# A change to a kernel

A Trainium2 kernel in raw Bass. Each change is traced through the code before it is run; then its result is given, and at the end why.

## The kernel

This version passes the check below. Parts that the changes do not touch are left out, as marked.

~~~python
from contextlib import ExitStack
from collections import namedtuple
import concourse.bass as bass
import numpy as np
from concourse import mybir
ALU = mybir.AluOpType
ACT = mybir.ActivationFunctionType
AX_X = mybir.AxisListType.X
F32 = mybir.dt.float32
BF16 = mybir.dt.bfloat16
I32 = mybir.dt.int32
P = 128
D = 128
S = 64
H = 16
HD = D // H
TG = 4
GT = TG * P
SG = GT // S
LANES = 2
INV = 5
BANK = 512
# ... lines 23 to 31 left out
OneHot = namedtuple("OneHot", "top index hot")
class Chain:
    def __init__(self, eng, sem, i=None, per=0):
        self.eng, self.sem, self.i, self.per, self.n = eng, sem, i, per, 0
# ... lines 36 to 39 left out
    def wait(self, n=None):
        n = self.n if n is None else n
        self.eng.wait_ge(self.sem, n if self.i is None else self.per * self.i + n)
    def close(self):
        assert self.i is None or self.per == self.n, f"a round has {self.n} steps, not {self.per}"
def wait(eng, sem, value):
    if not isinstance(value, int) or value > 0:
        eng.wait_ge(sem, value)
def settle(eng, k):
    eng.sem_inc(k.settled, 1)
def pipeline(eng, count, parts, unroll=2, behind=2):
# ... lines 51 to 54 left out
        for lag, part in parts:
# ... lines 56 to 69 left out
def upto(value, most):
    return min(value, most) if isinstance(value, int) else value
# ... lines 72 to 86 left out
def layernorm(dve, k, h, g):
    for j in range(TG):
        t = TG * g + j
        last = dve.tensor_scalar(h[:, j, :], k.x[:, t, :], k.mv[:, t, 0:1], k.rstd[:, bass.ds(t, 1)],
                                 ALU.subtract, ALU.mult)
    return last
# ... lines 93 to 103 left out
        last = dve.bn_aggr(k.mvn[:, u, j, :], k.bn6[:, u, j, :])
# ... lines 105 to 123 left out
    chain = Chain(dve, s.stats_chain, g, tiles)
# ... lines 125 to 129 left out
        last = dve.bn_aggr(k.mvn[:, par, j, :], k.bn6[:, par, j, :])
# ... lines 131 to 147 left out
def four_transposes(pe, k, out, src):
    for j in range(TG):
        last = pe.transpose(out[:, P * j:P * j + P], src[:, j, :], k.ident[:, :])
    return last
# ... lines 152 to 158 left out
        block = ctx.enter_context(nc.Block())
        @block.sync
        def _(sp):
            x = k.dram["x"].rearrange("(t p) c -> p t c", p=P)
            for n in range(PIECES):
                sp.dma_start(k.x[:, TP * n:TP * n + TP, :], x[:, TP * n:TP * n + TP, :]).then_inc(loaded[n], 16)
            sp.dma_start(k.consts[:, :], k.dram["consts"]).then_inc(s.consts, 16)
        @block.gpsimd
        def _(pool):
            pool.memset(k.pad[:, :], 0.0).then_inc(k.started, 1)
# ... lines 169 to 190 left out
        def sb(name, shape, dt=F32):
            return ctx.enter_context(nc.sbuf_tensor(f"l0a_{name}", shape, dt))
# ... lines 193 to 197 left out
        ctxT = sb("ctxT", [P, LANES, GT])
        h = sb("h", [P, LANES, TG, D])
        hT = sb("hT", [P, LANES, GT])
# ... lines 201 to 209 left out
        ps = k.psum
        block = ctx.enter_context(nc.Block())
# ... lines 212 to 275 left out
        def _(pool):
            new_x_pool(pool, k, s, k.NG)
# ... lines 278 to 356 left out
def phase_l0_ffn(nc, k):
    d = k.dram
    FC = F0 // P
    with ExitStack() as ctx:
        def sb(name, shape, dt=F32):
            return ctx.enter_context(nc.sbuf_tensor(f"l0f_{name}", shape, dt))
# ... lines 363 to 376 left out
        qT = sb("qT", [P, 2, GT], BF16)
# ... lines 378 to 381 left out
        half = sb("half", [P, TG])
        zero_cols = 2048
        zero = sb("zero", [P, zero_cols])
        ps = k.psum
        psb = [p.bitcast(BF16) for p in ps]
        block = ctx.enter_context(nc.Block())
# ... lines 388 to 533 left out
def attention_core(nc, k, name, r, softmax_scale, wo_name, mask=None, bo=None):
    assert k.NT % TG == 0
    with ExitStack() as ctx:
        def sb(n, shape, dt=F32):
            return ctx.enter_context(nc.sbuf_tensor(f"{name}_{n}", shape, dt))
        s = sems(nc, ctx, name, "biased xn_ready stats_chain stats_ready mv_copied weights cleared q_ready v_ready score_psum max_ready "
                 "centred exp_ready pT_psum pT_ready o_psum rec_ready o_ready y_psum")
        wo = sb("wo", [P, D])
        orow = sb("orow", [P, D])
        kbd = sb("kbd", [P, 2, 2, 4, S])
        qT = sb("qT", [P, 2, P])
        vbd = sb("vbd", [P, 2, 2, H // 2, 32])
        top = sb("top", [P, 16])
# ... lines 547 to 550 left out
        ps = k.psum
        block = ctx.enter_context(nc.Block())
        scores = k.banks[:, 0:4, 0:4 * S].rearrange("p a (b n) -> p a b n", n=S)
        oT_psum, sum_psum = ps[6][:, 0:P], ps[6][:, P:2 * P]
        y_psum = ps[7].rearrange("p (t c) -> p t c", c=D)
        @block.sync
        def _(sp):
            sp.dma_start(wo[:, :], k.dram[wo_name]).then_inc(s.weights, 16)
            sp.dma_start(orow[:, :], k.dram[bo or "zero_row"]).then_inc(s.weights, 16)
# ... lines 560 to 590 left out
            def copy_mv(t, j):
                if j == TG - 1:
                    pool.wait_ge(s.stats_ready, t + 1)
                    settle(pool, k)
                    pool.tensor_copy(k.mv[:, bass.ds(t - TG + 1, TG), :], k.mvn[:, 0]).then_inc(s.mv_copied, TG)
            pipeline(pool, k.NT, [(5, copy_mv), (2, add_bias), (0, prepare), (2, prepare_v)], unroll=TG)
        @block.tensor
        def _(pe):
# ... lines 599 to 615 left out
            def turn(t, j):
# ... lines 617 to 623 left out
            def weigh(t, j):
# ... lines 625 to 632 left out
                for b in range(2):
                    for a in range(4):
                        for e in range(2):
                            last = pe.matmul(oT_psum[32 * a:32 * a + 32, S * b:S * b + S], vbd[:, par, b, 2 * a + e, :],
                                             pT[:, par, 2 * a + e, S * b:S * b + S], start=(e == 0), stop=(e == 1),
                                             skip_group_check=True)
                last.then_inc(s.o_psum, 1)
            def project(t, j):
                pe.wait_ge(s.o_ready, t + 1)
                if j == 0:
                    wait(pe, s.xn_ready, t)
                pe.matmul(y_psum[:, j, :], oT[:, j % 2], wo[:, :], start=True, stop=True).then_inc(s.y_psum, 1)
            pipeline(pe, k.NT, [(1, score), (2, turn), (4, project), (3, weigh)], unroll=TG)
        @block.scalar
        def _(act):
            def copy_pT(t, j):
                act.wait_ge(s.pT_psum, t + 1)
                wait(act, s.o_psum, t - 1)
                act.copy(pT[:, j % 2].rearrange("p a n -> p (a n)"), k.banks[:, 4:6, :].rearrange("p a n -> p (a n)")).then_inc(s.pT_ready, 1)
            def exp(t, j):
                act.wait_ge(s.centred, t + 1)
                all_heads = prob[:, j % 2].rearrange("p a n -> p (a n)")
                act.activation(all_heads, all_heads, ACT.Exp, scale=softmax_scale).then_inc(s.exp_ready, 1)
            pipeline(act, k.NT, [(2, copy_pT), (1, exp)], unroll=TG)
        @block.vector
        def _(dve):
            dve.wait_ge(s.weights, 16 * 2)
            def centre(t, j):
                par = j % 2
                dve.wait_ge(s.score_psum, t + 1)
                dve.tensor_reduce(top[:, :].rearrange("p (a b) -> p a b", a=4), scores, AX_X, ALU.max).then_inc(s.max_ready, 1)
# ... lines 664 to 668 left out
            def normalise(t, j):
                par = j % 2
                dve.wait_ge(s.o_psum, t + 1)
# ... lines 672 to 674 left out
                dve.tensor_tensor(oT[:, par], oT_psum, rec[:, :], ALU.mult).then_inc(s.o_ready, 1)
            def new_x(t, j):
# ... lines 677 to 696 left out
def residents(nc, k, ctx, name, segments=None):
    return Residents(
        qT=ctx.enter_context(nc.sbuf_tensor(f"{name}_qT", [P, k.NT * P], F32)),
        kT=ctx.enter_context(nc.sbuf_tensor(f"{name}_kT", [P, k.NT * P], F32)),
        v2=ctx.enter_context(nc.sbuf_tensor(f"{name}_v2", [P, 2 * k.NT, D // 2], F32)),
        segments=segments and ctx.enter_context(nc.sbuf_tensor(f"{name}_segments", [P, k.NT], F32)))
def store_v2(dve, k, r, g):
    for p in range(2):
        half = slice(64 * p, 64 * p + 64)
        out = r.v2[half, bass.ds(SG * g, SG), :].rearrange("k q (j n) -> k q j n", n=HD)
        psum = k.banks[half, 6:8, :].rearrange("k b (q j n) -> k (b q) j n", j=HD, n=2 * HD)[:, :, :, HD * p:HD * p + HD]
        last = dve.tensor_scalar(out, psum, 0.0, None, ALU.add)
    return last
CORE_SEMS = ("weights x_read biased xn_ready stats_chain stats_ready mv_copied q_ready k_ready v_ready score_psum max_ready "
# ... lines 711 to 724 stand in the diff
        self.rec = sb("rec", [P, P])
        self.oT = sb("oT", [P, 2, P])
        ps = k.psum
        self.score_banks = (ps[0], ps[1])
        self.scores = k.banks[:, 0:2, :].rearrange("p a (h n) -> p (a h) n", n=S)
        self.pT_banks = (ps[2], ps[3])
        self.oT_psum, self.sum_psum = ps[4][:, 0:P], ps[4][:, P:2 * P]
        self.y_psum = ps[5].rearrange("p (t c) -> p t c", c=D)
    def clear_v(self, pool, done):
        pool.memset(self.vbd[:, :, :, :, :].rearrange("p a b c d -> p (a b c d)"), 0.0).then_inc(done, 1)
    def score(self, pe, t, r, mask=None):
        s, j, u = self.s, r % TG, r // TG
        pe.wait_ge(s.q_ready, t - j + TG)
        pe.wait_ge(s.k_ready, t - j + TG)
        wait(pe, s.centred, t)
        if mask is not None:
            for a in range(2):
# ... lines 742 to 747 stand in the diff
                keys = slice(P * j + S * b, P * j + S * b + S)
                last = pe.matmul(self.score_banks[a][S * b:S * b + S, :], self.qT[rows, u, keys], self.kbd[rows, u, :, keys],
                                 start=mask is None, stop=True, skip_group_check=True)
        last.then_inc(s.score_psum, 1)
    def turn(self, pe, t, r):
        s = self.s
        pe.wait_ge(s.exp_ready, t + 1)
        wait(pe, s.pT_ready, t)
# ... lines 756 to 759 left out
    def weigh(self, pe, t, r):
        s, j, u = self.s, r % TG, r // TG
        pe.wait_ge(s.pT_ready, t + 1)
        pe.wait_ge(s.v_ready, t - j + TG)
        wait(pe, s.o_ready, t)
        for a in range(4):
            for e in range(2):
                pe.matmul(self.sum_psum[32 * a:32 * a + 32, :], self.k.pairsum[:, 32 * e:32 * e + 32], self.pT[:, r % 2, 2 * a + e, :],
                          start=(e == 0), stop=(e == 1), skip_group_check=True)
# ... lines 769 to 775 stand in the diff
    def project(self, pe, t, r):
        s, j = self.s, r % TG
        pe.wait_ge(s.o_ready, t + 1)
        if j == 0:
            wait(pe, s.xn_ready, t)
        pe.matmul(self.y_psum[:, j, :], self.oT[:, r % 2], self.wo[:, :], start=True, stop=True).then_inc(s.y_psum, 1)
    def exp(self, act, t, r):
        s = self.s
        act.wait_ge(s.centred, t + 1)
        all_heads = self.prob[:, r % 2].rearrange("p a n -> p (a n)")
        act.activation(all_heads, all_heads, ACT.Exp, scale=self.scale).then_inc(s.exp_ready, 1)
    def copy_pT(self, act, t, r):
        s = self.s
        act.wait_ge(s.pT_psum, t + 1)
        wait(act, s.o_psum, t - 1)
        act.copy(self.pT[:, r % 2].rearrange("p a n -> p (a n)"), self.k.banks[:, 2:4, :].rearrange("p a n -> p (a n)"))\
            .then_inc(s.pT_ready, 1)
    def centre(self, dve, t, r):
        s = self.s
        dve.wait_ge(s.score_psum, t + 1)
        dve.tensor_reduce(self.top[:, :], self.scores, AX_X, ALU.max).then_inc(s.max_ready, 1)
# ... lines 797 to 800 left out
    def normalise(self, dve, t, r):
        s = self.s
        dve.wait_ge(s.o_psum, t + 1)
# ... lines 804 to 806 left out
        dve.tensor_tensor(self.oT[:, r % 2], self.oT_psum, self.rec[:, :], ALU.mult).then_inc(s.o_ready, 1)
    def new_x(self, dve, t, r):
# ... lines 809 to 813 left out
        chain = Chain(dve, s.stats_chain, tile, 1)
# ... lines 815 to 835 left out
    def copy_mv(self, pool, t, r):
# ... lines 837 to 841 left out
    def v_slots(self, u, p):
        half = slice(64 * p, 64 * p + 64)
        return self.vbd[half, u].rearrange("k q (a e) (f n) -> k (q a) (e f) n", e=2, f=2)[:, :, 0:4:3, HD * p:HD * p + HD]
def phase_l1_attention(nc, k):
    with ExitStack() as ctx:
        def sb(name, shape, dt=F32):
            return ctx.enter_context(nc.sbuf_tensor(f"l1a_{name}", shape, dt))
        s = sems(nc, ctx, "l1a", CORE_SEMS + "var_ready std_ready rstd_ready bk_ready cleared ctx_loaded hT_psum hT_ready q_psum k_psum v_psum row_psum row_ready")
        orow = sb("orow", [P, D])
        core = AttentionCore(nc, k, ctx, s, "l1a", float(HD) ** -0.5, orow[:, :])
# ... lines 852 to 855 left out
        ctxT = sb("ctxT", [P, 2, GT])
        h = sb("h", [P, TG, D])
        hT = sb("hT", [P, GT])
        hq_bank, k_bank = k.psum[6], k.psum[7]
        WEIGHTS = 16 * 8
        block = ctx.enter_context(nc.Block())
# ... lines 862 to 869 left out
            def load(g, u):
                wait(sp, s.v_psum, TG * (g - 1))
                wait(sp, s.ctx_loaded, 16 * g)
                sp.dma_start(ctxT[:, u, :], k.dram["ctxT"][:, bass.ds(g * GT, GT)]).then_inc(s.ctx_loaded, 16)
            pipeline(sp, k.NG, [(0, load)])
        @block.gpsimd
        def _(pool):
            core.clear_v(pool, s.cleared)
            pool.wait_ge(s.row_ready, 1)
            pipeline(pool, k.NT, [(8, lambda t, r: core.copy_mv(pool, t, r)), (1, lambda t, r: core.add_bias(pool, t, r))],
                     unroll=RING, behind=8)
# ... lines 881 to 964 left out
    shape = [P, z.shape[1], z.shape[2]]
# ... lines 966 to 971 left out
def weave(eng, count, deepest, step, unroll=2, behind=2):
# ... lines 973 to 984 left out
def phase_l1_ffn(nc, k):
    E = 16
# ... lines 987 to 989 left out
    with ExitStack() as ctx:
        def sb(name, shape, dt=F32):
            return ctx.enter_context(nc.sbuf_tensor(f"l1f_{name}", shape, dt))
# ... lines 993 to 1002 left out
        hT = sb("hT", [P, 2, GT])
# ... lines 1004 to 1011 left out
        qT = sb("qT", [P, GT])
        kT = sb("kT", [P, GT])
# ... lines 1014 to 1020 left out
        ps = k.psum
        h_bank, att_bank, rw_bank, y_bank, q_bank, k_bank, v_bank, out_bank = ps
        block = ctx.enter_context(nc.Block())
# ... lines 1024 to 1041 left out
        def _(pool):
            pipeline(pool, k.NG, [(2, lambda g, m: xb_pool(pool, k, s, g, m)),
                                  (3, lambda g, m: x_copy_pool(pool, k, s, g, m))])
# ... lines 1045 to 1050 left out
            def turn(g):
                pe.wait_ge(s.h_ready, g + 1)
                wait(pe, s.rw_ready, g)
                four_transposes(pe, k, h_bank, h).then_inc(s.hT_psum, 1)
# ... lines 1055 to 1130 left out
            def copy_hT(g, m):
                act.wait_ge(s.hT_psum, g + 1)
                wait(act, s.xe_ready, E * (g - 1))
                act.copy(hT[:, m, :], h_bank).then_inc(s.hT_ready, 1)
# ... lines 1135 to 1149 left out
            def exp(g):
                act.wait_ge(s.c_ready, g + 1)
                act.activation(prob[:, :, :], prob[:, :, :], ACT.Exp, scale=float(D) ** -0.5).then_inc(s.exp_ready, 1)
            def copy_pT(g):
                act.wait_ge(s.pT_psum, g + 1)
                act.copy(pT[:, :, :].rearrange("p t n -> p (t n)"), att_bank).then_inc(s.pT_ready, 1)
# ... lines 1156 to 1181 left out
        def _(dve):
# ... lines 1183 to 1201 left out
            def norm(g):
                wait(dve, s.hT_psum, g)
                layernorm(dve, k, h, g).then_inc(s.h_ready, 1)
            def gate(g, chain, part):
# ... lines 1206 to 1227 left out
                elif part == 5:
# ... lines 1229 to 1233 left out
                    dve.tensor_tensor(rw[:, :, 0:E], shifted, wide(rec), ALU.mult).then_inc(s.rw_ready, 1)
                    chain.close()
            def weigh_x(g, m, e):
                if e % EC == 0:
                    dve.wait_ge(rwb_loaded[e // EC], 16 * (g + 1))
                if e == 0:
                    dve.wait_ge(s.hT_ready, g + 1)
                wait(dve, s.qkv_psum, E * g + e - NB + 1)
                dve.tensor_tensor(xe[:, e % NB, :], hT[:, m, :], rwb[:, m, e, :], ALU.mult).then_inc(s.xe_ready, 1)
# ... lines 1243 to 1247 left out
            def centre(g):
                dve.wait_ge(s.score_psum, g + 1)
                sc = att_bank.rearrange("p (t n) -> p t n", n=P)
                dve.tensor_reduce(c1[:, 0, :], sc, AX_X, ALU.max).then_inc(s.c_chain, 1)
# ... lines 1252 to 1255 left out
            def normalise(g):
                dve.wait_ge(s.exp_ready, g + 1)
                dve.tensor_reduce(c1[:, 1, :], prob[:, :, :], AX_X, ALU.add).then_inc(s.c_chain, 1)
# ... lines 1259 to 1263 left out
            def new_x(g, m):
                dve.wait_ge(s.yt_psum, g + 1)
                def add(xn):
                    dve.tensor_tensor(xn, k.xb[:, m], y_bank.rearrange("p (t c) -> p t c", c=D), ALU.add).then_inc(s.xn_ready, 1)
                x_update_dve(dve, k, s, g, m, add)
            def step(n, m, live):
                chain = Chain(dve, s.g_chain, n, 24)
                for e in range(E):
# ... lines 1272 to 1275 left out
                    if e == 5 and live(3):
                        new_x(n - 3, m(3))
                    if e == 7 and live(2):
                        centre(n - 2)
                    if e == 9 and live(2):
                        normalise(n - 2)
                    if 8 <= e <= 13 and live(0):
                        gate(n, chain, e - 8)
                if live(2):
# ... lines 1285 to 1416 stand in the diff
TWO_PI_LOW = 2 * np.pi - 6.28125
def l3_projections(nc, k, r):
    NP = k.NT + 1
    with ExitStack() as ctx:
        def sb(name, shape, dt=F32):
            return ctx.enter_context(nc.sbuf_tensor(f"l3p_{name}", shape, dt))
        s = sems(nc, ctx, "l3p", "var_ready std_ready rstd_ready weights t_chain angles_ready trig_ready table_ready ctx_loaded "
                 "h_ready hT_psum hT_ready q_psum q_chain q_roped qT_psum q_stored k_psum k_chain k_roped kT_psum k_stored v_psum v_stored")
        wq = sb("wq", [P, 2 * D])
# ... lines 1426 to 1433 left out
        ctxT = sb("ctxT", [P, 2, GT])
        ctx2 = sb("ctx2", [P, 2, SG, 2, S])
        h = sb("h", [P, TG, D])
        hT = sb("hT", [P, 2, GT])
        part = sb("part", [P, TG, D])
        qr = sb("qr", [P, TG, D])
        kr = sb("kr", [P, TG, D])
        ps = k.psum
        block = ctx.enter_context(nc.Block())
        @block.sync
        def _(sp):
            for dst, name in ((wq, "L3_xattn_Wq2"), (wk, "L3_xattn_Wk2"), (wv, "L3_xattn_Wv"), (posi, "positions"), (segi, "segments")):
                sp.dma_start(dst[:, :], k.dram[name]).then_inc(s.weights, 16)
            def load(g, m):
                wait(sp, s.v_psum, g - 1)
                wait(sp, s.ctx_loaded, 48 * g)
                group = k.dram["ctxT"][:, bass.ds(g * GT, GT)]
                sp.dma_start(ctxT[:, m, :], group).then_inc(s.ctx_loaded, 16)
                for copy in range(2):
                    sp.dma_start(ctx2[:, m, :, copy, :], group.rearrange("c (q n) -> c q n", n=S)).then_inc(s.ctx_loaded, 16)
            pipeline(sp, k.NG, [(0, load)])
        @block.tensor
        def _(pe):
            pe.wait_ge(s.weights, 16 * 5)
            def turn(g, m):
                pe.wait_ge(s.h_ready, g + 1)
                wait(pe, s.hT_ready, g)
                wait(pe, s.q_stored, g - 2)
                four_transposes(pe, k, ps[0], h).then_inc(s.hT_psum, 1)
# ... lines 1463 to 1467 left out
            def project(g, m):
                pe.wait_ge(s.ctx_loaded, 48 * (g + 1))
                wait(pe, s.k_roped, g)
                both(4, ctxT[:, m], wk).then_inc(s.k_psum, 1)
# ... lines 1472 to 1489 left out
        def _(act):
# ... lines 1491 to 1494 left out
            def copy_hT(g, m):
                act.wait_ge(s.hT_psum, g + 1)
                wait(act, s.q_psum, g - 1)
                act.copy(hT[:, m, :], ps[0]).then_inc(s.hT_ready, 1)
            def store_k(g, m):
                act.wait_ge(s.kT_psum, g + 1)
                settle(act, k)
                act.copy(r.kT[:, bass.ds(GT * g, GT)], ps[1]).then_inc(s.k_stored, 1)
            def store_q(g, m):
                act.wait_ge(s.qT_psum, g + 1)
                settle(act, k)
                act.copy(r.qT[:, bass.ds(GT * g, GT)], ps[0]).then_inc(s.q_stored, 1)
# ... lines 1507 to 1534 left out
            def norm(g, m):
                wait(dve, s.hT_psum, g)
                layernorm(dve, k, h, g).then_inc(s.h_ready, 1)
# ... lines 1538 to 1563 left out
            def store_v(g, m):
                dve.wait_ge(s.v_psum, g + 1)
                store_v2(dve, k, r, g).then_inc(s.v_stored, 1)
# ... lines 1567 to 1572 left out
        block = ctx.enter_context(nc.Block())
# ... lines 1574 to 1589 left out
        def copy(pool, t, par, used):
            wait(pool, used, t - 1)
            settle(pool, k)
            pool.tensor_copy(mask_b[:, par], masks[:, bass.ds(t, 1), :]).then_inc(ready, 1)
# ... lines 1594 to 1599 left out
def phase_l3_ffn(nc, k):
    FC = F0 // P
    with ExitStack() as ctx:
        def sb(name, shape, dt=F32):
            return ctx.enter_context(nc.sbuf_tensor(f"l3f_{name}", shape, dt))
        w = namedtuple("L3Ffn", "in_T win wout scale b_in b_out most inv hidden")(
            in_T=sb("in_T", [P, FC, D]), win=sb("win", [P, FC, P], BF16), wout=sb("wout", [P, FC, D]),
            scale=sb("scale", [P, 4, FC]), b_in=sb("b_in", [P, FC]), b_out=sb("b_out", [P, D]),
# ... lines 1608 to 1619 left out
def l3_ffn_scales(nc, k, w):
    FC = F0 // P
# ... lines 1622 to 1624 left out
        top = ctx.enter_context(nc.sbuf_tensor("l3s_top", [P, 2], F32))
        block = ctx.enter_context(nc.Block())
        @block.sync
        def _(sp):
            for dst, name in ((w.in_T, "L3_ffn_W_inT"), (w.wout, "L3_ffn_W_out")):
                sp.dma_start(dst[:, :, :].rearrange("p a b -> p (a b)"), k.dram[name]).then_inc(s.weights, 16)
            for dst, name in ((w.b_in, "L3_ffn_b_in"), (w.b_out, "L3_ffn_b_out")):
                sp.dma_start(dst[:, :], k.dram[name]).then_inc(s.weights, 16)
        @block.tensor
        def _(pe):
            pe.wait_ge(s.win_ready, 1)
            for c in range(FC):
                last = pe.transpose(k.psum[0][:, P * c:P * c + P], w.in_T[:, c, :], k.ident)
            last.then_inc(s.win_psum, 1)
        @block.scalar
        def _(act):
            finish_stats_act(act, k, s)
            act.wait_ge(s.win_psum, 1)
            act.copy(w.win[:, :, :].rearrange("p a b -> p (a b)"), k.psum[0])
        @block.gpsimd
        def _(pool):
            most_of_all(pool, s, w, 0)
# ... lines 1647 to 1681 left out
def l3_ffn_up(nc, k, w):
    FC = F0 // P
    with ExitStack() as ctx:
        def sb(name, shape, dt=F32):
            return ctx.enter_context(nc.sbuf_tensor(f"l3u_{name}", shape, dt))
# ... lines 1687 to 1690 left out
        top = sb("top", [P, 2])
        ps = k.psum
        block = ctx.enter_context(nc.Block())
        @block.tensor
        def _(pe):
            def turn(g, m):
                pe.wait_ge(s.h_ready, g + 1)
                wait(pe, s.split_ready, g - 1)
                four_transposes(pe, k, ps[m], h[:, m]).then_inc(s.hT_psum, 1)
# ... lines 1700 to 1723 left out
        def _(pool):
            most_of_all(pool, s, w, 1)
# ... lines 1726 to 1753 left out
def l3_ffn_down(nc, k, w):
    FC = F0 // P
    with ExitStack() as ctx:
        def sb(name, shape, dt=F32):
            return ctx.enter_context(nc.sbuf_tensor(f"l3d_{name}", shape, dt))
        s = sems(nc, ctx, "l3d", "scale_chain f_chain f_ready y_psum xb_ready xn_ready stored")
        f = sb("f", [P, 2, FC, GT])
        ps = k.psum
        out = k.dram["out"].rearrange("(t p) c -> p t c", p=P)
        block = ctx.enter_context(nc.Block())
# ... lines 1764 to 1801 left out
EXPERTS = 8
def phase_l2_ffn(nc, k):
    FC = F0 // P
    with ExitStack() as ctx:
        def sb(name, shape, dt=F32):
            return ctx.enter_context(nc.sbuf_tensor(f"l2f_{name}", shape, dt))
# ... lines 1808 to 1816 left out
def l2_ffn_gate(nc, k, w):
    FC = F0 // P
    N = EXPERTS + 2
    RING4 = 4
    with ExitStack() as ctx:
        def sb(name, shape, dt=F32):
            return ctx.enter_context(nc.sbuf_tensor(f"l2g_{name}", shape, dt))
# ... lines 1824 to 1832 left out
        both = sb("both", [P, k.NT])
# ... lines 1834 to 1841 left out
        hot = sb("hot", [P, 2, TG + 1, EXPERTS], BF16)
# ... lines 1843 to 1851 left out
        block = ctx.enter_context(nc.Block())
# ... lines 1853 to 1873 left out
            def copy_mv(g, m):
                pool.wait_ge(s.stats_ready, g + 1)
                settle(pool, k)
                pool.tensor_copy(k.mv[:, bass.ds(TG * g, TG), :], k.mvn[:, m % 2]).then_inc(s.mv_copied, 1)
# ... lines 1878 to 1881 left out
        def _(pe):
            pe.wait_ge(s.weights, 16 * 7)
            pe.wait_ge(s.consts_ready, 2)
            def turn(g, m):
                pe.wait_ge(s.h_ready, g + 1)
                wait(pe, s.aT_ready, g)
                four_transposes(pe, k, a_bank, h[:, m]).then_inc(s.aT_psum, 1)
# ... lines 1889 to 1907 left out
            def count(g, m):
# ... lines 1909 to 1912 left out
                E = EXPERTS
# ... lines 1914 to 1933 left out
            def exp(g, m):
                act.wait_ge(s.shift_ready, g + 1)
                act.activation(gates[:, m % 2].rearrange("p a b -> p (a b)"), gates[:, m % 2].rearrange("p a b -> p (a b)"), ACT.Exp)\
                    .then_inc(s.gate_exp, 1)
# ... lines 1938 to 1945 left out
        def _(dve):
# ... lines 1947 to 1974 left out
            def shift(g, m):
                chain = Chain(dve, s.g_chain, g, 12)
                G = gates[:, m % 2]
# ... lines 1978 to 1986 left out
            def gate(g, m):
# ... lines 1988 to 1990 left out
                G = gates[:, m % 2]
# ... lines 1992 to 2054 left out
def l2_ffn_experts(nc, k, w):
    FC = F0 // P
    C = min(GT, w.cap)
    CT = C // P
    per = w.cap // C
    with ExitStack() as ctx:
        def sb(name, shape, dt=F32):
            return ctx.enter_context(nc.sbuf_tensor(f"l2e_{name}", shape, dt))
# ... lines 2063 to 2067 left out
        rows = sb("rows", [P, 2, CT, D])
# ... lines 2069 to 2071 left out
        ps = k.psum
        items = EXPERTS * per
        block = ctx.enter_context(nc.Block())
# ... lines 2075 to 2078 left out
        def _(sp):
            def load(n, m):
                wait(sp, s.rT_psum, n - 1)
                wait(sp, s.rows_loaded, 16 * n)
                sp.dma_start(rows[:, m % 2], w.sent[bass.ds(C * n, C), :].rearrange("(t p) c -> p t c", p=P)).then_inc(s.rows_loaded, 16)
            pipeline(sp, items, [(0, load)], unroll=2 * per)
# ... lines 2085 to 2149 left out
        rows = ctx.enter_context(nc.sbuf_tensor("l2h_rows", [P, k.NT, D], F32))
        bn6 = ctx.enter_context(nc.sbuf_tensor("l2h_bn6", [P, k.NT, 6], F32))
        block = ctx.enter_context(nc.Block())
# ... lines 2153 to 2203 left out
    return np.concatenate([np.asarray(a, np.float32) for a in constant_parts().values()], axis=1)
def constant_columns():
    at, columns = 0, {}
# ... lines 2207 to 2210 left out
def build_program(nc, dram, tokens):
    NT = tokens // P
    with ExitStack() as ctx:
        k = Core()
        k.dram, k.NT, k.NG = dram, NT, NT // TG
        k.x = ctx.enter_context(nc.sbuf_tensor("x", [P, NT, D], F32))
        k.mv = ctx.enter_context(nc.sbuf_tensor("mean_var", [P, NT, 2], F32))
        k.rstd = ctx.enter_context(nc.sbuf_tensor("rstd", [P, NT], F32))
# ... lines 2219 to 2226 left out
        k.consts = ctx.enter_context(nc.sbuf_tensor("consts", [P, dram["consts"].shape[1]], F32))
        k.identb = ctx.enter_context(nc.sbuf_tensor("identb", [P, P], BF16))
        k.twinb = ctx.enter_context(nc.sbuf_tensor("twinb", [P, P], BF16))
        k.same2b = ctx.enter_context(nc.sbuf_tensor("same2b", [P, GT], BF16))
# ... lines 2231 to 2241 left out
        k.before = constant("before")
        k.token = constant("token")
        k.count16 = constant("count16")
        k.count128 = constant("count128")
# ... lines 2246 to 2250 left out
        k.headmask8 = constant("headmask8")
        k.twin = constant("twin")
        k.pairsum = constant("pairsum")
        k.banks = ctx.enter_context(nc.psum_tensor("banks", [P, 8, BANK], F32))
        k.psum = [k.banks[:, b, :] for b in range(8)]
# ... lines 2256 to 2266 left out
def kernel(**inputs):
# ... lines 2268 to 2274 left out
    lay = {"x": a["x"].reshape(tokens, D), "ctxT": a["ctx_1024"].reshape(tokens, D).T, "consts": constants()}
    for n in ("L0_xattn_Wq", "L0_xattn_Wk", "L0_xattn_Wv", "L0_xattn_Wo"):
        lay[n] = a[n]
    def rows(v):
# ... lines 2279 to 2290 left out
    lay["positions"] = _np.concatenate([pos, _np.tile(a["L3_xattn_kv_pos_ids"], 2)[:, None]], axis=1)
# ... lines 2292 to 2299 left out
    lay["L2_ffn_res_output_w"] = a["L2_ffn_res_output_w"].reshape(F0 // P, P, D).transpose(1, 0, 2).reshape(P, F0)
    lay["L2_ffn_res_output_b_x4"] = _np.tile(a["L2_ffn_res_output_b"], TG)[None, :]
    lay["L2_ffn_attn_nw"] = a["L2_ffn_attn_nw"][:, None]
    lay["L2_ffn_attn_nb"] = a["L2_ffn_attn_nb"][:, None]
    lay["L2_ffn_expert_sets"] = _np.concatenate([
        a["L2_ffn_inter_w"].reshape(8, P, F0),
        a["L2_ffn_output_w"].reshape(8, F0 // P, P, D).transpose(0, 2, 1, 3).reshape(8, P, F0),
        a["L2_ffn_inter_b"].reshape(8, F0 // P, P).transpose(0, 2, 1),
        _np.broadcast_to(a["L2_ffn_output_b"][:, None, :], (8, P, D))], axis=2).reshape(8 * P, -1)
# ... lines 2309 to 2315 stand in the diff
    for n in "qkvo":
        lay[f"L1_xattn_W{n}T"] = a[f"L1_xattn_W{n}"].T
    for n in "qk":
        lay[f"L1_xattn_b{n}"] = a[f"L1_xattn_b{n}"][:, None]
    lay["L1_xattn_bv"] = a["L1_xattn_bv"][:, None]
    lay["L1_xattn_bo"] = rows(a["L1_xattn_bo"])
    lay["L0_ffn_w1T"] = a["L0_ffn_w1"].T
    lay["L0_ffn_w2T"] = a["L0_ffn_w2"].T.reshape(F0 // P, P, D).transpose(1, 0, 2).reshape(P, F0)
    lay["L0_ffn_b1"] = rows(a["L0_ffn_b1"])
    lay["L0_ffn_b2"] = rows(a["L0_ffn_b2"])
    for n in ("L0_xattn_bq", "L0_xattn_bk", "L0_xattn_bo"):
        lay[n + "_x4"] = _np.tile(a[n], TG)[None, :]
# ... lines 2328 to 2337 left out
~~~

## The check

Each version is built for the chip and then run in the instruction-level simulator with its race detector on. The run must end, and the outputs must be finite and agree with the reference within bounds. A version can fail by a data race, a semaphore race, a deadlock, NaN or inf, wrong values, a read of memory that it has not written, or a refusal by the build. The simulator fills memory that was never written with NaN and refuses most reads of bytes that still belong to an earlier tile.

## Change 1, to the kernel above

~~~diff
--- before.py
+++ after.py
@@ -711,14 +711,14 @@
              "centred exp_ready pT_psum pT_ready o_psum rec_ready o_ready y_psum ")
 RING = 2 * TG
 class AttentionCore:
-    def __init__(self, nc, k, ctx, s, name, softmax_scale, bias=None):
+    def __init__(self, nc, k, ctx, s, name, softmax_scale, bias=None, v_pairs=H // 2):
         def sb(n, shape, dt=F32):
             return ctx.enter_context(nc.sbuf_tensor(f"{name}_{n}", shape, dt))
-        self.k, self.s, self.scale, self.bias = k, s, softmax_scale, bias
+        self.k, self.s, self.scale, self.bias, self.v_pairs = k, s, softmax_scale, bias, v_pairs
         self.wo = sb("wo", [P, D])
         self.qT = sb("qT", [P, 2, GT])
         self.kbd = sb("kbd", [P, 2, 8, GT])
-        self.vbd = sb("vbd", [P, 2, SG, H // 2, 32])
+        self.vbd = sb("vbd", [P, 2, SG, v_pairs, 32])
         self.top = sb("top", [P, H])
         self.prob = sb("prob", [P, 2, H, S])
         self.pT = sb("pT", [P, 2, 8, P])
@@ -742,6 +742,8 @@
                 rows = slice(64 * a, 64 * a + 64)
                 pe.matmul(self.score_banks[a], self.k.twinb[rows, :], mask[rows].unsqueeze(1).to_broadcast([64, 8, S]),
                           start=True, stop=False, skip_group_check=True)
+        else:
+            settle(pe, self.k)
         for a in range(2):
             rows = slice(64 * a, 64 * a + 64)
             for b in range(2):
@@ -769,7 +771,7 @@
         for b in range(2):
             for a in range(4):
                 for e in range(2):
-                    last = pe.matmul(self.oT_psum[32 * a:32 * a + 32, S * b:S * b + S], self.vbd[:, u, 2 * j + b, 2 * a + e, :],
+                    last = pe.matmul(self.oT_psum[32 * a:32 * a + 32, S * b:S * b + S], self.vbd[:, u, 2 * j + b, (2 * a + e) % self.v_pairs, :],
                                      self.pT[:, r % 2, 2 * a + e, S * b:S * b + S], start=(e == 0), stop=(e == 1),
                                      skip_group_check=True)
         last.then_inc(s.o_psum, 1)
@@ -1285,132 +1287,172 @@
                     for e in range(E):
                         weigh_ao(n - 2, m(2), e)
             weave(dve, k.NG, 3, step)
-def l2_projections(nc, k, r):
+def phase_l2_attention(nc, k):
     with ExitStack() as ctx:
         def sb(name, shape, dt=F32):
-            return ctx.enter_context(nc.sbuf_tensor(f"l2p_{name}", shape, dt))
-        s = sems(nc, ctx, "l2p", "var_ready std_ready rstd_ready weights ctx_loaded h_ready hT_psum hT_ready q_psum q_stored score_psum "
-                 "hot_chain hot_ready kvw_psum kvw_ready hotT_psum hotT_ready k_psum k_stored v_psum v_stored")
+            return ctx.enter_context(nc.sbuf_tensor(f"l2c_{name}", shape, dt))
+        s = sems(nc, ctx, "l2a", CORE_SEMS + "var_ready std_ready rstd_ready cleared shift_ready ctx_loaded h_ready hT_psum hT_ready "
+                 "q_psum q_copied choice_psum hot_chain hot_ready kvw_ready hotT_psum hotT_ready k_psum v_psum")
+        core = AttentionCore(nc, k, ctx, s, "l2a", float(HD) ** -0.5, v_pairs=2)
         wq = sb("wq", [P, D])
-        wkv = sb("wkv", [P, 2 * D])
-        ctxT = sb("ctxT", [P, 4, GT])
+        wkv = sb("wkv", [P, 2 * HD])
+        ctxT = sb("ctxT", [P, 2, GT])
+        shift = sb("shift", [P, k.NT])
         h = sb("h", [P, TG, D])
-        hT = sb("hT", [P, 2, GT])
+        hT = sb("hT", [P, GT])
         q = sb("q", [P, 2, GT])
-        kvw = sb("kvw", [P, 2, TG, 2 * D])
+        kw = sb("kw", [P, TG, H, HD])
+        vw = sb("vw", [P, TG, HD])
+        top = sb("top", [P, TG])
+        index = sb("index", [P, TG])
+        marks = sb("marks", [P, TG, S])
         hot = sb("hot", [P, TG, P])
-        top = sb("top", [P, 2, TG])
-        hotT = sb("hotT", [P, SG, 2, S])
-        ps = k.psum
+        hotT = sb("hotT", [P, GT])
+        q_bank, c_bank = k.psum[6], k.psum[7]
+        choice = c_bank[:, 0:TG * S].rearrange("p (t n) -> p t n", n=S)
+        kvw = c_bank[:, TG * S:TG * S + TG * 2 * HD].rearrange("p (t n) -> p t n", n=2 * HD)
+        WEIGHTS = 16 * 3
         block = ctx.enter_context(nc.Block())
+        def at_group(part):
+            return lambda t, r: part(t, r // TG) if r % TG == 0 else None
         @block.sync
         def _(sp):
-            sp.dma_start(wq[:, :], k.dram["L2_xattn_WqT"]).then_inc(s.weights, 16)
-            sp.dma_start(wkv[:, :], k.dram["L2_xattn_WkvT_heads"]).then_inc(s.weights, 16)
-            def load(g, m):
-                wait(sp, s.kvw_psum, g - 3)
+            for dst, name in ((wq, "L2_xattn_WqT"), (wkv, "L2_xattn_WkvT"), (core.wo, "L2_xattn_WcT")):
+                sp.dma_start(dst[:, :], k.dram[name]).then_inc(s.weights, 16)
+            def load(g, u):
+                wait(sp, s.kvw_ready, TG * (g - 1))
                 wait(sp, s.ctx_loaded, 16 * g)
-                sp.dma_start(ctxT[:, m, :], k.dram["ctxT"][:, bass.ds(g * GT, GT)]).then_inc(s.ctx_loaded, 16)
-            pipeline(sp, k.NG, [(1, load)], unroll=4, behind=4)
+                sp.dma_start(ctxT[:, u, :], k.dram["ctxT"][:, bass.ds(g * GT, GT)]).then_inc(s.ctx_loaded, 16)
+            pipeline(sp, k.NG, [(0, load)])
+        @block.gpsimd
+        def _(pool):
+            pool.memset(hot[:, :, :].rearrange("p t n -> p (t n)"), 0.0).then_inc(s.cleared, 1)
+            core.clear_v(pool, s.cleared)
+            def keep_q(at, u):
+                pool.wait_ge(s.q_copied, at + TG)
+                wait(pool, s.score_psum, at - TG)
+                pool.tensor_copy(core.qT[:, u, :], q[:, u, :]).then_inc(s.q_ready, TG)
+            pipeline(pool, k.NT, [(15, lambda t, r: core.copy_mv(pool, t, r)), (9, at_group(keep_q))], unroll=RING, behind=8)
         @block.tensor
         def _(pe):
-            pe.wait_ge(s.weights, 16 * 2)
-            def turn(g, m):
-                pe.wait_ge(s.h_ready, g + 1)
-                wait(pe, s.hT_ready, g)
-                four_transposes(pe, k, ps[0], h).then_inc(s.hT_psum, 1)
-            def keys(g, m):
-                pe.wait_ge(s.hotT_ready, g + 1)
-                pe.wait_ge(s.kvw_ready, g + 1)
-                pe.wait_ge(s.q_stored, upto(g + 3, k.NG))
-                wait(pe, s.k_stored, g)
-                for j in range(TG):
-                    last = pe.matmul(ps[1][:, P * j:P * j + P], kvw[:, m % 2, j, 0:D], hotT[:, 2 * j:2 * j + 2, 0, :],
+            pe.wait_ge(s.weights, WEIGHTS)
+            pe.wait_ge(s.cleared, 2)
+            def turn(at, u):
+                pe.wait_ge(s.h_ready, at + TG)
+                wait(pe, s.k_ready, at - TG)
+                four_transposes(pe, k, q_bank, h).then_inc(s.hT_psum, TG)
+            def queries(at, u):
+                pe.wait_ge(s.hT_ready, at + TG)
+                pe.matmul(q_bank, wq[:, :], hT[:, :], start=True, stop=True).then_inc(s.q_psum, TG)
+            def choose(at, u):
+                pe.wait_ge(s.q_copied, at + TG)
+                pe.wait_ge(s.ctx_loaded, 4 * at + 16)
+                wait(pe, s.v_ready, at)
+                for j in range(TG):
+                    pe.matmul(kvw[:, j, :], ctxT[:, u, P * j:P * j + P], wkv[:, :], start=True, stop=True)
+                for j in range(TG):
+                    for b in range(2):
+                        seq = slice(P * j + S * b, P * j + S * b + S)
+                        last = pe.matmul(choice[S * b:S * b + S, j, :], q[:, u, seq], ctxT[:, u, seq], start=True, stop=True)
+                last.then_inc(s.choice_psum, TG)
+            def turn_hot(at, u):
+                pe.wait_ge(s.hot_ready, at + TG)
+                pe.wait_ge(s.kvw_ready, at + TG)
+                four_transposes(pe, k, c_bank, hot).then_inc(s.hotT_psum, TG)
+            def values(at, u):
+                pe.wait_ge(s.hotT_ready, at + TG)
+                for b in range(SG):
+                    for p in range(2):
+                        last = pe.matmul(c_bank[64 * p:64 * p + 64, HD * b:HD * b + HD], hotT[:, S * b:S * b + S], vw[:, b // 2, :],
+                                         start=True, stop=True)
+                last.then_inc(s.v_psum, TG)
+            def keys(at, u):
+                pe.wait_ge(s.hotT_ready, at + TG)
+                pe.wait_ge(s.q_copied, upto(at + 2 * TG, k.NT))
+                for j in range(TG):
+                    last = pe.matmul(q_bank[:, P * j:P * j + P], kw[:, j].rearrange("p h n -> p (h n)"), hotT[:, P * j:P * j + P],
                                      start=True, stop=True)
-                last.then_inc(s.k_psum, 1)
-            def values(g, m):
-                wait(pe, s.v_stored, g)
-                for b in range(SG):
-                    last = pe.matmul(ps[6 + b // 4][:, D * (b % 4):D * (b % 4) + D], hotT[:, b], kvw[:, m % 2, b // 2, D:2 * D],
-                                     start=True, stop=True)
-                last.then_inc(s.v_psum, 1)
-            def queries(g, m):
-                pe.wait_ge(s.hT_ready, g + 1)
-                wait(pe, s.k_stored, g - 2)
-                wait(pe, s.q_stored, g)
-                pe.matmul(ps[1], wq[:, :], hT[:, m % 2, :], start=True, stop=True).then_inc(s.q_psum, 1)
-            def score(g, m):
-                pe.wait_ge(s.q_stored, g + 1)
-                pe.wait_ge(s.ctx_loaded, 16 * (g + 1))
-                wait(pe, s.hot_ready, g)
-                pe.matmul(ps[2], k.identb[:, :], k.same2b[:, :], start=True, stop=False, skip_group_check=True)
-                for j in range(TG):
-                    last = pe.matmul(ps[2][:, P * j:P * j + P], q[:, m % 2, P * j:P * j + P], ctxT[:, m, P * j:P * j + P],
-                                     start=False, stop=True, skip_group_check=True)
-                last.then_inc(s.score_psum, 1)
-            def project(g, m):
-                wait(pe, s.kvw_ready, g)
-                for j in range(TG):
-                    last = pe.matmul(ps[4 + j // 2][:, 2 * D * (j % 2):2 * D * (j % 2) + 2 * D], ctxT[:, m, P * j:P * j + P], wkv[:, :],
-                                     start=True, stop=True)
-                last.then_inc(s.kvw_psum, 1)
-            def turn_hot(g, m):
-                pe.wait_ge(s.hot_ready, g + 1)
-                wait(pe, s.hotT_ready, g)
-                four_transposes(pe, k, ps[3], hot).then_inc(s.hotT_psum, 1)
-            pipeline(pe, k.NG, [(0, turn), (4, keys), (4, values), (1, queries), (3, project), (2, score), (3, turn_hot)], unroll=4)
+                last.then_inc(s.k_psum, TG)
+            pipeline(pe, k.NT, [(11, lambda t, r: core.score(pe, t, r)), (12, lambda t, r: core.turn(pe, t, r)),
+                                (14, lambda t, r: core.project(pe, t, r)), (13, lambda t, r: core.weigh(pe, t, r)),
+                                (3, at_group(turn)), (4, at_group(queries)), (5, at_group(choose)), (7, at_group(turn_hot)),
+                                (8, at_group(values)), (9, at_group(keys))], unroll=RING, behind=8)
         @block.scalar
         def _(act):
             finish_stats_act(act, k, s)
-            def copy_hT(g, m):
-                act.wait_ge(s.hT_psum, g + 1)
-                wait(act, s.q_psum, g - 1)
-                act.copy(hT[:, m % 2, :], ps[0]).then_inc(s.hT_ready, 1)
-            def store_k(g, m):
-                act.wait_ge(s.k_psum, g + 1)
+            act.wait_ge(s.shift_ready, 1)
+            def norm(at, u):
+                wait(act, s.hT_psum, at)
                 settle(act, k)
-                act.copy(r.kT[:, bass.ds(GT * g, GT)], ps[1]).then_inc(s.k_stored, 1)
-            def store_q(g, m):
-                act.wait_ge(s.q_psum, g + 1)
-                wait(act, s.score_psum, g - 1)
-                settle(act, k)
-                act.copy(q[:, m % 2, :], ps[1])
-                act.copy(r.qT[:, bass.ds(GT * g, GT)], ps[1]).then_inc(s.q_stored, 1)
-            def copy_hotT(g, m):
-                act.wait_ge(s.hotT_psum, g + 1)
-                wait(act, s.v_psum, g)
-                for copy in range(2):
-                    last = act.copy(hotT[:, :, copy, :], ps[3].rearrange("p (b n) -> p b n", n=S))
-                last.then_inc(s.hotT_ready, 1)
-            pipeline(act, k.NG, [(0, copy_hT), (4, store_k), (1, store_q), (3, copy_hotT)], unroll=4)
+                for n in range(TG):
+                    last = act.activation(h[:, n, :], k.x[:, bass.ds(at + n, 1), :], ACT.Identity, bias=shift[:, bass.ds(at + n, 1)],
+                                          scale=k.rstd[:, bass.ds(at + n, 1)])
+                last.then_inc(s.h_ready, TG)
+            def copy_hT(at, u):
+                act.wait_ge(s.hT_psum, at + TG)
+                wait(act, s.q_psum, at)
+                act.copy(hT[:, :], q_bank).then_inc(s.hT_ready, TG)
+            def copy_q(at, u):
+                act.wait_ge(s.q_psum, at + TG)
+                wait(act, s.q_ready, at - TG)
+                wait(act, s.choice_psum, at - TG)
+                act.copy(q[:, u, :], q_bank).then_inc(s.q_copied, TG)
+            def copy_kvw(at, u):
+                act.wait_ge(s.choice_psum, at + TG)
+                wait(act, s.k_psum, at)
+                act.copy(vw[:, :, :], kvw[:, :, HD:2 * HD])
+                act.copy(kw[:, :, :, :], kvw[:, :, 0:HD].unsqueeze(2).to_broadcast([P, TG, H, HD])).then_inc(s.kvw_ready, TG)
+            def copy_hotT(at, u):
+                act.wait_ge(s.hotT_psum, at + TG)
+                wait(act, s.k_psum, at)
+                act.copy(hotT[:, :], c_bank).then_inc(s.hotT_ready, TG)
+            def spread_k(at, u, slots):
+                act.wait_ge(s.k_psum, at + TG)
+                wait(act, s.score_psum, at - TG)
+                for n in slots:
+                    last = act.activation(core.kbd[:, u, n, :], q_bank, ACT.Copy, scale=k.headmask8[:, n:n + 1])
+                return last
+            pipeline(act, k.NT, [(12, lambda t, r: core.copy_pT(act, t, r)), (11, lambda t, r: core.exp(act, t, r)),
+                                 (3, at_group(copy_hT)), (4, at_group(copy_q)), (5, at_group(copy_kvw)), (7, at_group(copy_hotT)),
+                                 (9, at_group(lambda at, u: spread_k(at, u, range(0, 4)))),
+                                 (10, at_group(lambda at, u: spread_k(at, u, range(4, 8)).then_inc(s.k_ready, TG))),
+                                 (0, at_group(norm))], unroll=RING, behind=8)
         @block.vector
         def _(dve):
             finish_stats_dve(dve, k, s)
-            def norm(g, m):
-                wait(dve, s.hT_psum, g)
-                layernorm(dve, k, h, g).then_inc(s.h_ready, 1)
-            def store_v(g, m):
-                dve.wait_ge(s.v_psum, g + 1)
-                store_v2(dve, k, r, g).then_inc(s.v_stored, 1)
-            def copy_kvw(g, m):
-                dve.wait_ge(s.kvw_psum, g + 1)
-                wait(dve, s.v_psum, g - 1)
-                dve.tensor_copy(kvw[:, m % 2].rearrange("p t n -> p (t n)"), k.banks[:, 4:6, :].rearrange("p b n -> p (b n)"))\
-                    .then_inc(s.kvw_ready, 1)
-            def choose(g, m):
-                chain = Chain(dve, s.hot_chain, g, 5)
-                dve.wait_ge(s.score_psum, g + 1)
-                wait(dve, s.hotT_psum, g)
-                first_max(dve, chain, ps[2].rearrange("p (t n) -> p t n", n=P), k.count128,
-                          OneHot(top=top[:, 0, :], index=top[:, 1, :], hot=hot[:, :, :]))
-                dve.sem_inc(s.hot_ready, 1)
-                chain.close()
-            pipeline(dve, k.NG, [(0, norm), (4, store_v), (3, copy_kvw), (2, choose)], unroll=4)
-def phase_l2_attention(nc, k):
-    with ExitStack() as ctx:
-        r = residents(nc, k, ctx, "l2")
-        l2_projections(nc, k, r)
-        attention_core(nc, k, "l2a", r, float(HD) ** -0.5, "L2_xattn_WcT")
+            dve.scalar_tensor_tensor(out=shift[:, :], in0=k.mv[:, :, 0], scalar=-1.0, in1=k.rstd[:, :], op0=ALU.mult, op1=ALU.mult)\
+                .then_inc(s.shift_ready, 1)
+            dve.wait_ge(s.cleared, 2)
+            def choose(at, u):
+                go = lambda ins: ins.then_inc(s.hot_chain, 1)
+                wide = lambda ap: ap.unsqueeze(2).to_broadcast([P, TG, S])
+                count = k.count128[:, S:P].unsqueeze(1).to_broadcast([P, TG, S])
+                dve.wait_ge(s.choice_psum, at + TG)
+                go(dve.tensor_reduce(top[:, :], choice, AX_X, ALU.max))
+                dve.wait_ge(s.hot_chain, at + 1)
+                go(dve.tensor_tensor(marks[:, :, :], choice, wide(top[:, :]), ALU.is_equal))
+                dve.wait_ge(s.hot_chain, at + 2)
+                go(dve.tensor_tensor(marks[:, :, :], marks[:, :, :], count, ALU.mult))
+                dve.wait_ge(s.hot_chain, at + 3)
+                go(dve.tensor_reduce(index[:, :], marks[:, :, :], AX_X, ALU.min))
+                dve.wait_ge(s.hot_chain, at + 4)
+                wait(dve, s.hotT_psum, at)
+                for b in range(2):
+                    rows = slice(S * b, S * b + S)
+                    last = dve.tensor_tensor(hot[rows, :, rows], count[rows], wide(index[:, :])[rows], ALU.is_equal)
+                last.then_inc(s.hot_ready, TG)
+            def store_v(at, u):
+                dve.wait_ge(s.v_psum, at + TG)
+                wait(dve, s.o_psum, at - TG)
+                for p in range(2):
+                    half = slice(64 * p, 64 * p + 64)
+                    slots = core.vbd[half, u].rearrange("k q e (f n) -> k q (e f) n", f=2)[:, :, 0:4:3, HD * p:HD * p + HD]
+                    last = dve.tensor_copy(slots, c_bank[half, 0:SG * HD].rearrange("k (q n) -> k q n", n=HD).unsqueeze(2)
+                                           .to_broadcast([64, SG, 2, HD]))
+                last.then_inc(s.v_ready, TG)
+            pipeline(dve, k.NT, [(11, lambda t, r: core.centre(dve, t, r)), (13, lambda t, r: core.normalise(dve, t, r)),
+                                 (14, lambda t, r: core.new_x(dve, t, r)), (6, at_group(choose)), (8, at_group(store_v))],
+                     unroll=RING, behind=8)
 HALF = HD // 2
 LOOKBACK = 4
 TWO_PI_HIGH = 6.28125
@@ -2309,7 +2351,7 @@
     lay["L2_xattn_WqT"] = a["L2_xattn_Wq"].T
     lay["L2_xattn_WcT"] = a["L2_xattn_Wc"].T
     kv = a["L2_xattn_Wkv"].T
-    lay["L2_xattn_WkvT_heads"] = _np.concatenate([_np.tile(kv[:, :HD], H), _np.tile(kv[:, HD:], H)], axis=1)
+    lay["L2_xattn_WkvT"] = kv
     lay["L1_ffn_sim_matrix"] = a["L1_ffn_sim_matrix"]
     lay["L1_ffn_gates"] = rows(a["L1_ffn_gates"])
     lay["zero_row"] = _np.zeros((P, D), _np.float32)
~~~

### Trace

1. Hunks in order.
- `AttentionCore.__init__`: new `v_pairs`, default `H // 2`; `vbd` becomes `[P, 2, SG, v_pairs, 32]`.
- `score`: `settle(pe, self.k)` when there is no mask.
- `weigh`: the `vbd` index becomes `(2 * a + e) % self.v_pairs`.
- `l2_projections` and the old `phase_l2_attention` go. A fused phase replaces them, with PSUM banks 0 to 5 for the core, `q_bank` = 6 and `c_bank` = 7, and ring buffers indexed by `u`.
- `kernel`: `L2_xattn_WkvT` (`[D, 16]`) replaces `L2_xattn_WkvT_heads`.

2. `v_pairs`. With the default 8, `(2*a+e) % 8` is the old index. With 2 it is `e`. Head pair 2a+e sits in columns 16e to 16e+15 of its 32-wide block, and all heads share one V, so only `e` matters. `store_v` forms `(e f)` with f=2 and takes `0:4:3`, that is (0,0) and (1,1), at column `HD * p`: e=0 fills columns 0..15 and e=1 fills 16..31. The destination is [64, 8, 2, 8], and the source [64, 8, 8] is broadcast to the same shape. The zeros come from `clear_v`, and DVE has `wait_ge(s.cleared, 2)`.

3. `settle` is only a semaphore increment; no printed wait names `k.settled`. It neither guards nor blocks anything here.

4. Names and space. `weights`, `q_ready`, `k_ready`, `v_ready`, `score_psum` and `o_psum` come from `CORE_SEMS`; the rest are listed. Three weight DMAs give 48 = `WEIGHTS`. The large buffers are kbd at 32768 bytes per partition, prob and pT at 8192 each, and qT, ctxT, q and vbd at 4096 each. The residents are gone, so space shrinks.

5. Bank 6, groups at=0, 4, 8. The PE order is turn(0) at step 3, queries(0) 4, turn(4) 7, queries(4) 8, keys(0) 9, turn(8) 11, queries(8) 12, keys(4) 13. Does turn(4) overwrite queries(0) before `copy_q` reads it? `turn` itself has `wait(pe, s.k_ready, at - TG)`, which is 0 here. But `choose(0)` at step 5 on the same queue has `pe.wait_ge(s.q_copied, at + TG)`, so PE already holds q_copied >= 4. Keys(0) waits for `upto(at + 2 * TG, k.NT)` = 8, so queries(4) is out. Turn(8) waits for k_ready >= 4, which the second half of `spread_k(0)` gives. Queries wait for `hT_ready`. In the last group `upto` caps the value at NT, which `copy_q` reaches.

6. Bank 7. `choose` writes choice in columns 0..255 and kvw in 256..319, 320 of 512 columns. `turn_hot` overwrites all of it after `hot_ready` and `kvw_ready`. DVE's two reads of choice end before `hot_ready`, by the waits at+1 and at+2. `values` follows `hotT_ready`, and the next `choose` has `wait(pe, s.v_ready, at)`, so `store_v` has read. Every matmul here is a single start=True product, so cleared has_written bits destroy no partial sum. The transposes fill all 512 columns before `copy_hotT` reads them.

7. After `choice_psum`, may ACT's `copy_kvw` and DVE's reduce read bank 7 together? Yes; no printed line orders them. The Trainium skill's PSUM page says two engines on one bank and quadrant collide, reads against reads included. The columns are disjoint and neither access writes. Their lags are 5 and 6, but that is not an order. For the simulator's byte-level race check this is no write conflict; whether it also models bank collisions between reads is not shown. This stays open as the main B risk.

8. SBUF ring reuse.
- `q[u]`: `copy_q` waits q_ready >= at-4 and choice_psum >= at-4, covering both readers of group at-8.
- `core.qT[u]` and `kbd[u]` wait score_psum >= at-4, which covers tile at-5.
- `vbd[u]` waits o_psum >= at-4.
- `ctxT[u]`: group g waits kvw_ready >= 4(g-1), after group g-2's `choice_psum`. The reader's `4 * at + 16` equals 16(g+1).
- `kw`, `vw` and `hotT` wait k_psum >= at; keys come after values on PE.
- `h` waits hT_psum >= at; `hT` waits q_psum >= at.
- `hot` waits hotT_psum >= at.

9. The DVE chain adds four to `hot_chain` per group of four tiles, so waits at+1..at+4 match exactly: 1..4, then 5..8. Could the next reduce overwrite `index` while the `hot` writes still read it? The next `choice_psum` needs v_ready, which needs values, hotT and finally `hot_ready`. That closes it.

10. Meaning of the choice. Each 64-token sequence gets its own 64 by 64 scores, so the mask product is not needed. `marks` is the equality times `count128[:, S:P]`, and the minimum selects the first maximum if those counts are negative and ascending. The table's values are left out; using it with a min fits that form. `hot[rows, :, rows]` fills only the diagonal blocks, with zeros from the memset elsewhere. `hotT` columns S*b..S*b+63 against `vw[:, b // 2, :]` then pick the right sequence. `kw` repeats the 8 key columns over 16 heads, equal to the old host tiling.

11. Normalisation: `shift` is -mean*rstd and ACT forms x*rstd + shift, the same quantity. ACT waits `shift_ready`. DVE read rstd directly in the removed `norm`; the end of `finish_stats_dve` is left out, so its completion wait cannot be quoted. `k.x` tile t is rewritten only by `new_x` behind y_psum, which descends from `h_ready`. `k.mv` is rewritten behind `stats_ready`, likewise downstream. The input `k.x[:, bass.ds(at + n, 1), :]` has a unit dimension that `h[:, n, :]` lacks; the element counts agree, and the builder's tolerance is not shown.

12. Operand rules: `tensor_tensor(marks, choice, ...)` has one PSUM input. The `hot` inputs start on the same partitions, 0 or 64. `keep_q` on GpSimd touches SBUF only, and ACT and DVE write no PSUM.

13. Could the schedule deadlock? At step at+5 ACT's `copy_kvw(at)` needs k_psum >= at from keys(at-4), also PE step at+5. PE reaches it after `choose(at)`, which needs q_copied >= at+4 (ACT step at+4) and v_ready >= at (DVE step at+4). Keys(at-4) needs hotT_ready >= at, from ACT step at+3. There is no cycle. `turn(at)` needs k_ready >= at-4 from ACT step at+2, before step at+3. `store_v(at)` needs weigh(at-5) at PE step at+8, listed before `values`. Score(at) is at 11, `spread_k` ends at 10. At the tail every target counted in tiles stops at NT.

14. The core runs without a bias, and `add_bias` is not scheduled. `new_x`'s first lines are left out; `bias=None` was already the constructor default, and no printed line waits on `biased` or `x_read`.

15. No certain fault was found. Ranked residual risks are the unordered reads of bank 7, then a builder refusal of the dynamic ACT operands, then the hidden parts of `new_x`. The riskiest new access is the reuse of bank 6 by turn(4), closed by `choose`'s `pe.wait_ge(s.q_copied, at + TG)`. The forecast is a pass.

Verdict before the run: it passes the check (chance of passing: 73 in 100).

### Result

The version failed with a data race.

~~~text
PsumBankConflict: PSUM bank conflict (core 0): Activation READ(banks) and the earlier DVE READ(banks) both use PSUM bank 7, partitions 0-31, and nothing orders them: the earlier instruction is DVE instruction #2994 and engine Activation is only synchronized with DVE instructions through #2993.
Prior Instruction I-11575 : DVE TensorReduce wait:S[l2a_choice_psum]>=4 out=[dt.float32@l2c_top_set:[[4, 128], [1, 4]]] in=[dt.float32@banks_set+3584:[[4096, 128], [64, 4], [1, 64]]] op=AluOpType.max axis=AxisListType.X  update:S[l2a_hot_chain]++1
Current Instruction I-11035 : ACT TensorCopy wait:S[l2a_choice_psum]>=4 out=[dt.float32@l2c_vw_set:[[32, 128], [1, 32]]] in=[dt.float32@banks_set+3848:[[4096, 128], [16, 4], [1, 8]]] 
~~~

## Trying a fix

Step 7 of the trace found this fault: after `choice_psum` >= 4, ACT's `copy_kvw` (I-11035) and DVE's `tensor_reduce` (I-11575, #2994) both read PSUM bank 7, unordered. ACT must follow both DVE reads of `choice`: `hot_chain` >= `at + 2` supplies that.

~~~diff
--- before.py
+++ after.py
@@ -1400,4 +1400,5 @@
             def copy_kvw(at, u):
                 act.wait_ge(s.choice_psum, at + TG)
+                act.wait_ge(s.hot_chain, at + 2)
                 wait(act, s.k_psum, at)
                 act.copy(vw[:, :, :], kvw[:, :, HD:2 * HD])
~~~

The second `hot_chain` increment of a group comes from the last DVE read of `choice`, so both reads end before ACT starts; later increments follow DVE's own wait on that count. The new risk is a deadlock, since `copy_kvw` at lag 5 now waits for DVE's lag 6. The printed PE and DVE work before that needs only ACT work issued earlier. Left-out waits in the core, or a second fault hidden so far, remain possible; a pass is more likely. Chance of passing: 76 in 100.

The patched version passed the check.

The pass confirms that `hot_chain` >= `at + 2` orders ACT's copies behind both DVE reads of `choice`, and that no deadlock follows; nothing was run on a chip. It is a cure, and gives up the overlap of `copy_kvw` with those reads. "ACT must follow both DVE reads" is too strong: either order would do, so a wait in DVE's `choose` for `kvw_ready` >= `at + TG` before its first read is another mend.

## Why change 1 failed

The rule is by bank and quadrant, so disjoint columns do not help, and one `choice_psum` count orders neither reader after the other. Before the change the engines had separate banks: DVE read the scores in `ps[2]` and the `kvw` product in banks 4 and 5, while the printed ACT parts read banks 0, 1 and 3.

A chip would be harmed if the reads overlap: the Trainium skill's PSUM page measures ScalarE-read with VectorE-read in one bank and quadrant, even at disjoint columns, as raising `PSUM_COLLISION`, with mostly wrong data for the readers. The kernel on a chip: not run.

The trace in hindsight. Step 7 found the exact pair and then set it aside: "For the simulator's byte-level race check this is no write conflict; whether it also models bank collisions between reads is not shown." The skill rule cited in that same step was enough to treat the unordered pair as a fault. Assuming a byte-level check was unsupported, and step 15 then called the pair a residual risk and forecast a pass.

Step 6 ordered the PE writes in bank 7 but looked only at writers against readers. Step 11's unit-dimension doubt was no refusal: the version was built and ran to the race, and the patched version passed with that line unchanged. Step 13 found no cycle; the patched version adds a wait of ACT's lag 5 on DVE's lag 6, and that order ran to the end too.

Step 4's "so space shrinks" does not follow from the printed lines. The size of the removed residents depends on `NT`, whose value is not printed, and the new phase adds larger buffers such as `kbd`. That the version was built and ran shows only that it fits.

To carry over. When a change lets two engines use one PSUM bank and quadrant, check that every pair of their accesses is ordered, reads against reads included, even when the columns are disjoint. Two waits on the same semaphore value do not by themselves order either reader after the other.
